# A change to a kernel

A Trainium2 kernel in raw Bass. Each change is traced through the code before it is run; then its result is given, and at the end why.

## The inputs

From the reference program:

~~~python
kernel_name = 'mk_rec_standalone_d1_rec_r8_9e02f9'
_drawn_inputs = setup_inputs
def setup_inputs(seed: int=0):
    np.random.seed(seed)
    _w = jnp.asarray
    def _rec_inputs():
        import jax
        import jax.numpy as jnp
        _rk = jax.random.key(seed)
        r_input_data = jax.random.uniform(jax.random.fold_in(_rk, 1), (512, 12500), jnp.float32, 0.0, 1)
        return r_input_data
    r_input_data = _rec_inputs()
    def _L0_rec_setup():
        import jax, jax.numpy as jnp
        import numpy as np
        B, N_DIMS, EMBED_DIM = (1024, 12500, 16)
        H1, H2 = (128, 64)
        def _xavier(key, shape):
            fan_in, fan_out = (shape[-1], shape[-2] if len(shape) > 1 else shape[-1])
            lim = jnp.sqrt(6.0 / (fan_in + fan_out)).astype(jnp.float32)
            return jax.random.uniform(key, shape, jnp.float32, -lim, lim)
        key = jax.random.key(seed)
        ks = jax.random.split(key, 9)
        input_data = jax.random.uniform(ks[0], (B, N_DIMS), jnp.float32)
        W_lin = _xavier(ks[1], (1, N_DIMS))
        b_lin = jnp.zeros((1,), jnp.float32)
        factors = _xavier(ks[2], (N_DIMS, EMBED_DIM))
        W1 = _xavier(ks[3], (H1, EMBED_DIM))
        b1 = jnp.zeros((H1,), jnp.float32)
        W2 = _xavier(ks[4], (H2, H1))
        b2 = jnp.zeros((H2,), jnp.float32)
        W3 = _xavier(ks[5], (1, H2))
        b3 = jnp.zeros((1,), jnp.float32)
        return {'input_data': input_data, 'W_lin': W_lin, 'b_lin': b_lin, 'factors': factors, 'W1': W1, 'b1': b1, 'W2': W2, 'b2': b2, 'W3': W3, 'b3': b3}
    _L0_rec_all = _L0_rec_setup()
    _L0_rec_in = {k: v for k, v in _L0_rec_all.items() if k in ('W_lin', 'b_lin', 'factors', 'W1', 'b1', 'W2', 'b2', 'W3', 'b3')}
    del _L0_rec_all
    return {'r_input_data': r_input_data, 'L0_rec_W_lin': _L0_rec_in['W_lin'], 'L0_rec_b_lin': _L0_rec_in['b_lin'], 'L0_rec_factors': _L0_rec_in['factors'], 'L0_rec_W1': _L0_rec_in['W1'], 'L0_rec_b1': _L0_rec_in['b1'], 'L0_rec_W2': _L0_rec_in['W2'], 'L0_rec_b2': _L0_rec_in['b2'], 'L0_rec_W3': _L0_rec_in['W3'], 'L0_rec_b3': _L0_rec_in['b3']}
def setup_inputs(seed=0):
    import zlib
    import numpy as np
    out = dict(_drawn_inputs(seed))
    spreads = {'L0_rec_b1': (0.0, 0.8), 'L0_rec_b2': (0.0, 2.0)}
    factors = {'L0_rec_W2': 4.205,
     'r_input_data': 3.761,
     'L0_rec_W_lin': 8.0,
     'L0_rec_factors': 4.932,
     'L0_rec_W1': 7.117}
    for name, (base, spread) in spreads.items():
        noise = np.random.default_rng([zlib.crc32(name.encode()), seed]).standard_normal(out[name].shape)
        drawn = base * np.exp(spread * noise) if base else spread * noise
        out[name] = jnp.asarray(drawn.astype(out[name].dtype))
    for name, factor in factors.items():
        out[name] = (out[name] * factor).astype(out[name].dtype)
    return out
~~~

## The kernel

This version passes the check below.

~~~python
from contextlib import ExitStack
import concourse.bass as bass
from concourse import mybir
F32 = mybir.dt.float32
BF16 = mybir.dt.bfloat16
ALU = mybir.AluOpType
ACT = mybir.ActivationFunctionType
AX_X = mybir.AxisListType.X
P = 128
B = 512
D = 12500
E = 16
H1, H2 = 128, 64
QUAD = 32
TILES = P // QUAD
BLOCK = B // TILES
HALF = B // 2
CHUNKS = -(-D // P)
LAST_ROWS = D - (CHUNKS - 1) * P
W = E + 1
ROWS = W + 1
GROUP = TILES
XW = GROUP * B
ROW = XW + GROUP * W
RING = 4
LAPS = 6
GROUPS = LAPS * RING
assert GROUPS * GROUP + 2 == CHUNKS
ENDS = (P, LAST_ROWS)
SQUARES = ((0, XW // 2), (XW // 2, XW))
EARLY = RING - 1
C_W1 = 0
C_W2 = C_W1 + H1
C_W3 = C_W2 + H2
C_B2 = C_W3 + 2
C_SUMS = C_B2 + 1
C_A = C_SUMS + 2
C_B = C_A + 1
C_PAIR = C_B + 1
C_END = C_PAIR + TILES
C_ALL = C_END + 2 * W
ONE_LIN, ONE = 30, 31
def build(nc, groups, end0, end1, params, out):
    with ExitStack() as ctx:
        def sb(name, shape, dt=F32):
            return ctx.enter_context(nc.sbuf_tensor(name, shape, dt))
        def psum(name, shape):
            return ctx.enter_context(nc.psum_tensor(name, shape, F32))
        def sem(name):
            return ctx.enter_context(nc.semaphore(name))
        xw = sb("xw", [P, RING, ROW])
        sq = sb("sq", [P, RING, XW])
        fsq = sb("fsq", [P, RING, GROUP * E])
        gz = sb("gz", [P, RING, GROUP * ROWS])
        xe = sb("xe", [P, 2, B])
        sqe = sb("sqe", [P, 2, B])
        fsqe = sb("fsqe", [P, 2, E])
        ge = sb("ge", [P, 2])
        par = sb("par", [P, C_ALL])
        pick = sb("pick", [QUAD, P], BF16)
        ones = sb("ones", [QUAD, B], BF16)
        zeros = sb("zeros", [QUAD, B], BF16)
        warm = sb("warm", [P, 1])
        emb_sb = sb("emb_sb", [P, B])
        h1_sb = sb("h1_sb", [P, B])
        h2_sb = sb("h2_sb", [P, HALF])
        line = sb("line", [P, BLOCK])
        s2 = sb("s2", [P, BLOCK])
        sig = sb("sig", [P, BLOCK])
        y = sb("y", [P, BLOCK])
        emb = psum("emb", [P, B])
        h2 = psum("h2", [P, B])
        h1 = [psum(f"h1_{q}", [P, B]) for q in range(TILES)]
        sums = psum("sums", [P, B])
        fin = psum("fin", [P, B])
        loaded = [sem(f"loaded{r}") for r in range(RING)]
        end_loaded = [sem(f"end_loaded{t}") for t in range(2)]
        par_loaded = sem("par_loaded")
        cleared = sem("cleared")
        inits_set = sem("inits_set")
        act_squared = sem("act_squared")
        dve_squared = sem("dve_squared")
        embedded = sem("embedded")
        squares_used = sem("squares_used")
        fsq_done = sem("fsq_done")
        g_done = sem("g_done")
        end_fsq = sem("end_fsq")
        end_g = sem("end_g")
        emb_copied = [sem(f"emb_copied{q}") for q in range(TILES)]
        h1_done = sem("h1_done")
        h1_relu = [sem(f"h1_relu{q}") for q in range(TILES)]
        h2_done = sem("h2_done")
        h2_relu = sem("h2_relu")
        sums_done = sem("sums_done")
        line_done = sem("line_done")
        s2_done = sem("s2_done")
        fin_done = sem("fin_done")
        sig_done = sem("sig_done")
        y_done = sem("y_done")
        stored = sem("stored")
        def factors(r):
            return xw[:, r, XW:ROW].rearrange("p (c k) -> p c k", k=W)[:, :, 0:E]
        def quarter(q):
            return slice(q * BLOCK, (q + 1) * BLOCK)
        def squares_weights(r, c):
            return gz[:, r, c * ROWS:(c + 1) * ROWS]
        h2_bank = (h2, emb)
        def pair(k):
            return slice(k * BLOCK, (k + 1) * BLOCK)
        b2 = par[:, C_B2:C_B2 + 1]
        block = ctx.enter_context(nc.Block())
        @block.sync
        def _(sp):
            for n in range(GROUPS):
                if n >= RING:
                    sp.wait_ge(embedded, n - RING + 1)
                    sp.wait_ge(act_squared, n - RING + 2)
                    sp.wait_ge(dve_squared, n - RING + 2)
                sp.dma_start(xw[:, n % RING, :], groups[n]).then_inc(loaded[n % RING], 16)
                if n == 0:
                    sp.dma_start(par[:, :], params).then_inc(par_loaded, 16)
            for t, end in enumerate((end0, end1)):
                sp.dma_start(xe[0:ENDS[t], t, :], end).then_inc(end_loaded[t], 16)
            sp.wait_ge(y_done, 1)
            sp.dma_start(out.rearrange("(q b) -> q b", b=BLOCK), y[::QUAD, :]).then_inc(stored, 16)
            sp.wait_ge(stored, 16)
        @block.gpsimd
        def _(pool):
            nc.gpsimd.memset(pick[:, :], 0.0).then_inc(cleared, 1)
            nc.gpsimd.memset(ones[:, :], 0.0).then_inc(cleared, 1)
            nc.gpsimd.memset(zeros[:, :], 0.0).then_inc(inits_set, 1)
            pool.wait_ge(cleared, 2)
            nc.gpsimd.memset(pick[0:1, ONE_LIN:ONE + 1], 1.0).then_inc(inits_set, 1)
            nc.gpsimd.memset(ones[0:1, :], 1.0).then_inc(inits_set, 1)
            nc.gpsimd.memset(sq[:, RING - 1, 0:XW // 2], 0.0).then_inc(act_squared, 1)
            nc.gpsimd.memset(sq[:, RING - 1, XW // 2:XW], 0.0).then_inc(dve_squared, 1)
            nc.gpsimd.memset(gz[:, :, :], 0.0).then_inc(squares_used, EARLY)
        @block.scalar
        def _(act):
            nc.scalar.activation(warm[:, :], nc.const_aps.tensor(0.0, (P, 1), F32), ACT.Sigmoid)
            a, b = SQUARES[0]
            with act.Fori(0, LAPS) as lap:
                for r in range(RING):
                    act.wait_ge(loaded[r], (lap + 1) * 16)
                    act.wait_ge(squares_used, lap * RING + r + 1)
                    nc.scalar.activation(sq[:, r, a:b], xw[:, r, a:b], ACT.Square).then_inc(act_squared, 1)
            for t, rows in enumerate(ENDS):
                act.wait_ge(end_loaded[t], 16)
                nc.scalar.activation(sqe[0:rows, t, 0:HALF], xe[0:rows, t, 0:HALF], ACT.Square).then_inc(act_squared, 1)
            act.wait_ge(embedded, GROUPS + 2)
            for q in range(TILES):
                nc.scalar.copy(emb_sb[:, quarter(q)], emb[:, quarter(q)]).then_inc(emb_copied[q], 1)
            for q in (2, 3):
                act.wait_ge(h1_done, q + 1)
                nc.scalar.activation(h1_sb[:, quarter(q)], h1[q][:, 0:BLOCK], ACT.Relu).then_inc(h1_relu[q], 1)
            act.wait_ge(par_loaded, 16)
            act.wait_ge(h2_done, 4)
            nc.scalar.activation(h2_sb[:, pair(1)], h2_bank[1][:, 0:BLOCK], ACT.Relu, bias=b2).then_inc(h2_relu, 1)
            act.wait_ge(fin_done, 1)
            nc.scalar.activation(sig[:, :], fin[:, 0:BLOCK], ACT.Sigmoid).then_inc(sig_done, 1)
        @block.vector
        def _(dve):
            def factor_squares(dst, f):
                return nc.vector.scalar_tensor_tensor(out=dst, in0=f, scalar=-0.5, in1=f, op0=ALU.mult, op1=ALU.mult)
            def square(dst, src):
                nc.vector.tensor_tensor(dst, src, src, ALU.mult).then_inc(dve_squared, 1)
            dve.wait_ge(par_loaded, 16)
            end_factors = par[:, C_END:C_ALL].rearrange("p (c k) -> p c k", k=W)[:, :, 0:E]
            factor_squares(fsqe[:, :, :], end_factors).then_inc(end_fsq, 1)
            dve.wait_ge(end_fsq, 1)
            nc.vector.tensor_reduce(ge[:, :], fsqe[:, :, :], AX_X, ALU.add).then_inc(end_g, 1)
            a, b = SQUARES[1]
            with dve.Fori(0, LAPS) as lap:
                for r in range(RING):
                    dve.wait_ge(loaded[r], (lap + 1) * 16)
                    dve.wait_ge(squares_used, lap * RING + r + 1)
                    slot = fsq[:, r, :].rearrange("p (c k) -> p c k", k=E)
                    factor_squares(slot, factors(r)).then_inc(fsq_done, 1)
                    square(sq[:, r, a:b], xw[:, r, a:b])
                    dve.wait_ge(fsq_done, lap * RING + r + 1)
                    sums_at = gz[:, r, :].rearrange("p (c k) -> p c k", k=ROWS)[:, :, W]
                    nc.vector.tensor_reduce(sums_at, slot, AX_X, ALU.add).then_inc(g_done, 1)
            for t, rows in enumerate(ENDS):
                dve.wait_ge(end_loaded[t], 16)
                square(sqe[0:rows, t, HALF:B], xe[0:rows, t, HALF:B])
            for q in (0, 1):
                dve.wait_ge(h1_done, q + 1)
                nc.vector.tensor_scalar(h1_sb[:, quarter(q)], h1[q][:, 0:BLOCK], 0.0, None, ALU.max).then_inc(h1_relu[q], 1)
            dve.wait_ge(sums_done, 1)
            nc.vector.tensor_scalar(line[:, :], sums[:, 0:BLOCK], par[:, C_A:C_A + 1], par[:, C_B:C_B + 1],
                                    ALU.mult, ALU.add).then_inc(line_done, 1)
            dve.wait_ge(line_done, 1)
            nc.vector.tensor_tensor(s2[:, :], sums[:, 0:BLOCK], line[:, :], ALU.mult).then_inc(s2_done, 1)
            dve.wait_ge(h2_done, 2)
            nc.vector.tensor_scalar(h2_sb[:, pair(0)], h2_bank[0][:, 0:BLOCK], b2, 0.0, ALU.add, ALU.max).then_inc(h2_relu, 1)
            dve.wait_ge(sig_done, 1)
            nc.vector.tensor_scalar(y[:, :], sig[:, :], 5.0, 0.5, ALU.mult, ALU.add).then_inc(y_done, 1)
        @block.tensor
        def _(pe):
            def add(acc, weights, data):
                return nc.tensor.matmul(acc, weights, data, start=False, stop=True, skip_group_check=True)
            pe.wait_ge(inits_set, 3)
            nc.tensor.matmul(emb[:, :], pick[:, :], ones[:, :], start=True, stop=True)
            for acc in (sums, fin):
                nc.tensor.matmul(acc[:, 0:BLOCK], zeros[:, 0:P], zeros[:, 0:BLOCK], start=True, stop=True)
            def emb_products(r):
                for c in range(GROUP):
                    last = add(emb[QUAD * c:QUAD * c + W, :], xw[:, r, XW + c * W:XW + (c + 1) * W],
                               xw[:, r, c * B:(c + 1) * B])
                return last
            def square_products(r):
                for c in range(GROUP):
                    last = add(emb[QUAD * c:QUAD * c + ROWS, :], squares_weights(r, c), sq[:, r, c * B:(c + 1) * B])
                return last
            pe.wait_ge(squares_used, EARLY)
            with pe.Fori(0, LAPS) as lap:
                for r in range(RING):
                    pe.wait_ge(act_squared, lap * RING + r + 1)
                    pe.wait_ge(dve_squared, lap * RING + r + 1)
                    pe.wait_ge(g_done, lap * RING + r)
                    square_products((r - 1) % RING).then_inc(squares_used, 1)
                    pe.wait_ge(loaded[r], (lap + 1) * 16)
                    emb_products(r).then_inc(embedded, 1)
            def column(c):
                return par[:, c:c + 1]
            def by_quarters(acc, width, weights, data, rows=P):
                for q in range(TILES):
                    last = add(acc[QUAD * q:QUAD * q + width, quarter(q)], weights[0:rows, :], data[0:rows, quarter(q)])
                return last
            def row_product(acc, weights, data, width=1):
                for q in range(TILES):
                    last = add(acc[QUAD * q:QUAD * q + width, 0:BLOCK], weights(q), data(q))
                return last
            def quarters(t):
                return lambda q: t[:, quarter(q)]
            pe.wait_ge(par_loaded, 16)
            for t, rows in enumerate(ENDS):
                pe.wait_ge(end_loaded[t], 16)
                by_quarters(emb, W, par[:, C_END + t * W:C_END + (t + 1) * W], xe[:, t, :], rows).then_inc(embedded, 1)
            def group_squares(c):
                row_product(fin, lambda q: squares_weights(RING - 1, c)[:, W:ROWS],
                            lambda q: sq[:, RING - 1, c * B + q * BLOCK:c * B + (q + 1) * BLOCK])
            def second_layer(q):
                pe.wait_ge(h1_relu[q], 1)
                rows = slice(q % 2 * H2, (q % 2 + 1) * H2)
                nc.tensor.matmul(h2_bank[q // 2][rows, 0:BLOCK], par[:, C_W2:C_W2 + H2], h1_sb[:, quarter(q)],
                                 start=True, stop=True).then_inc(h2_done, 1)
            pe.wait_ge(act_squared, GROUPS + 1)
            pe.wait_ge(dve_squared, GROUPS + 1)
            pe.wait_ge(g_done, GROUPS)
            group_squares(0)
            group_squares(1)
            for q in range(TILES):
                pe.wait_ge(emb_copied[q], 1)
                nc.tensor.matmul(h1[q][:, 0:BLOCK], par[:, C_W1:C_W1 + H1], emb_sb[:, quarter(q)],
                                 start=True, stop=True).then_inc(h1_done, 1)
            row_product(sums, lambda q: par[:, C_SUMS:C_SUMS + 2], quarters(emb_sb), 2).then_inc(sums_done, 1)
            group_squares(2)
            second_layer(0)
            second_layer(1)
            group_squares(3)
            second_layer(2)
            second_layer(3)
            pe.wait_ge(end_g, 1)
            for t, rows in enumerate(ENDS):
                pe.wait_ge(act_squared, GROUPS + t + 2)
                pe.wait_ge(dve_squared, GROUPS + t + 2)
                row_product(fin, lambda q: ge[0:rows, t:t + 1], lambda q: sqe[0:rows, t, quarter(q)])
            pe.wait_ge(s2_done, 1)
            row_product(fin, lambda q: par[:, C_PAIR + q:C_PAIR + q + 1], lambda q: s2[:, :])
            pe.wait_ge(h2_relu, 2)
            row_product(fin, lambda q: par[:, C_W3 + q % 2:C_W3 + q % 2 + 1],
                        lambda q: h2_sb[:, pair(q // 2)]).then_inc(fin_done, 1)
def kernel(r_input_data, L0_rec_W_lin, L0_rec_b_lin, L0_rec_factors, L0_rec_W1, L0_rec_b1,
           L0_rec_W2, L0_rec_b2, L0_rec_W3, L0_rec_b3):
    import numpy as np
    import concourse.bacc as bacc
    from concourse.bass_utils import run_bass_kernel_spmd
    xt = np.asarray(r_input_data).T
    weights = np.concatenate([np.asarray(L0_rec_factors), np.asarray(L0_rec_W_lin).T], axis=1)
    full = GROUPS * GROUP * P
    groups = np.concatenate([
        xt[:full].reshape(GROUPS, GROUP, P, B).transpose(0, 2, 1, 3).reshape(GROUPS, P, XW),
        weights[:full].reshape(GROUPS, GROUP, P, W).transpose(0, 2, 1, 3).reshape(GROUPS, P, GROUP * W)], axis=2)
    end0, end1 = np.ascontiguousarray(xt[full:full + P]), np.ascontiguousarray(xt[full + P:])
    params = np.zeros((P, C_ALL), np.float32)
    for q in range(0, P, QUAD):
        params[q:q + E, C_W1:C_W1 + H1] = np.asarray(L0_rec_W1).T
        params[q:q + E, C_SUMS] = 1
        params[q + E:q + ROWS, C_SUMS + 1] = 1
        params[q, C_A] = 0.5
        params[q + 1, C_B] = 1
        params[q:q + 2, C_PAIR + q // QUAD] = 1
    params[ONE, C_W1:C_W1 + H1] = np.asarray(L0_rec_b1)
    params[:, C_W2:C_W2 + H2] = np.asarray(L0_rec_W2).T
    for h in range(2):
        params[h * H2:(h + 1) * H2, C_W3 + h] = np.asarray(L0_rec_W3)[0]
        params[h * H2:(h + 1) * H2, C_B2] = np.asarray(L0_rec_b2)
    params[ONE_LIN, C_SUMS + 1] = np.asarray(L0_rec_b_lin)[0]
    params[ONE, C_SUMS + 1] = np.asarray(L0_rec_b3)[0]
    for t in range(2):
        end = weights[full + t * P:full + (t + 1) * P]
        params[:len(end), C_END + t * W:C_END + (t + 1) * W] = end
    nc = bacc.Bacc("TRN2", target_bir_lowering=False, num_devices=1)
    arrays = {"groups": groups, "end0": end0, "end1": end1, "params": params}
    args = [nc.dram_tensor(name, a.shape, F32, kind="ExternalInput").ap() for name, a in arrays.items()]
    args.append(nc.dram_tensor("out", (B,), F32, kind="ExternalOutput").ap())
    build(nc, *args)
    return run_bass_kernel_spmd(nc, [arrays], core_ids=[0]).results[0]["out"]
~~~

## The check

Each version is built for the chip and then run in the instruction-level simulator with its race detector on. The run must end, and the outputs must be finite and agree with the reference within bounds. A version can fail by a data race, a semaphore race, a deadlock, NaN or inf, wrong values, a read of memory that it has not written, or a refusal by the build. The simulator fills memory that was never written with NaN and refuses most reads of bytes that still belong to an earlier tile.

## Change 1, to the kernel above

~~~diff
--- before.py
+++ after.py
@@ -134,7 +134,8 @@
             nc.gpsimd.memset(ones[0:1, :], 1.0).then_inc(inits_set, 1)
             nc.gpsimd.memset(sq[:, RING - 1, 0:XW // 2], 0.0).then_inc(act_squared, 1)
             nc.gpsimd.memset(sq[:, RING - 1, XW // 2:XW], 0.0).then_inc(dve_squared, 1)
-            nc.gpsimd.memset(gz[:, :, :], 0.0).then_inc(squares_used, EARLY)
+            nc.gpsimd.memset(gz[:, 0:EARLY, :], 0.0).then_inc(squares_used, EARLY)
+            nc.gpsimd.memset(gz[:, EARLY, :], 0.0).then_inc(g_done, 1)
         @block.scalar
         def _(act):
             nc.scalar.activation(warm[:, :], nc.const_aps.tensor(0.0, (P, 1), F32), ACT.Sigmoid)
@@ -217,7 +218,7 @@
                 for r in range(RING):
                     pe.wait_ge(act_squared, lap * RING + r + 1)
                     pe.wait_ge(dve_squared, lap * RING + r + 1)
-                    pe.wait_ge(g_done, lap * RING + r)
+                    pe.wait_ge(g_done, lap * RING + r + 1)
                     square_products((r - 1) % RING).then_inc(squares_used, 1)
                     pe.wait_ge(loaded[r], (lap + 1) * 16)
                     emb_products(r).then_inc(embedded, 1)
@@ -247,7 +248,7 @@
                                  start=True, stop=True).then_inc(h2_done, 1)
             pe.wait_ge(act_squared, GROUPS + 1)
             pe.wait_ge(dve_squared, GROUPS + 1)
-            pe.wait_ge(g_done, GROUPS)
+            pe.wait_ge(g_done, GROUPS + 1)
             group_squares(0)
             group_squares(1)
             for q in range(TILES):
~~~

### Trace

1. The hunks, in order.
   - Hunk 1 (gpsimd): the single memset of `gz[:, :, :]` with `squares_used` +3 is split. `gz[:, 0:EARLY, :]` (slots 0 to 2) carries `squares_used` +3, and `gz[:, EARLY, :]` (slot 3, 4*18 = 72 columns) carries `g_done` +1.
   - Hunk 2 (tensor loop): the wait on `g_done` goes from `lap * RING + r` to that plus 1.
   - Hunk 3 (tensor tail): the wait on `g_done` goes from 24 to 25.

2. Operands. `gz` is [128, 4, 72] F32 in SBUF. `gz[:, 0:3, :]` is [128, 3, 72] and `gz[:, 3, :]` is [128, 72]. Both start at partition 0, inside the tensor, and a GpSimd memset of SBUF is an existing form here. The two pieces together cover all the old bytes, and no space is added.

3. Totals on `g_done`. DVE adds one per group, 24 in all, and GpSimd now adds one, giving 25. The tail wait of 25 therefore needs every increment and is exact. In the loop, trip n (n = 4*lap + r) waits for n+1. Trip 0 wants 1, a middle trip n = 12 wants 13, and the last, n = 23, wants 24. If the GpSimd increment is among them, these mean n reduces plus the slot 3 clear, which is what `square_products((r - 1) % RING)` reads.

4. Can it deadlock? Trip 0 needs `act_squared` 1, `dve_squared` 1 and `g_done` 1, and GpSimd supplies all three without waiting on PE. Trip n needs reduces 0 to n-1. Reduce k waits for `squares_used` at k+1, and PE has brought that to 3+n before trip n, so k+1 <= n is satisfied. The counts leave no cycle.

5. Who guards slots 0 to 2? DVE writes `sums_at` in `gz[:, 0, :]` after `squares_used` >= 1, which at first only the slots 0 to 2 memset can supply, in one jump to 3. The clear of those slots precedes the reduces. The older pieces `sq[:, RING - 1, ...]` stand before that memset in the same GpSimd queue, and PE also has `pe.wait_ge(squares_used, EARLY)`. For them the arrangement is as before.

6. Who guards slot 3? PE at trip 0 executes `square_products(3)`, reading `gz[:, 3, ...]`. Its only guard is `g_done` >= 1, since `squares_used` >= 3 now fires on the memset before the slot 3 clear. Must that one unit come from GpSimd? The other producer is DVE's `tensor_reduce(sums_at, ...)` with `.then_inc(g_done, 1)`. For r = 0 it waits for `par_loaded`, `end_fsq`, `loaded[0]` >= 16, `squares_used` >= 1 and `fsq_done` >= 1. None of these depends on the slot 3 memset. `squares_used` reaches 3 when the earlier memset completes, and from there DVE and GpSimd run with nothing between them.

7. The alternative schedule by hand: the slots 0 to 2 clear completes, `squares_used` = 3. DVE does its squares and reduce 0, `g_done` = 1. PE's wait for 1 passes while the slot 3 clear is unfinished, and the matmul weights come from uncleared bytes. Trip 1 is open too: the wait for 2 can be met by reduces 0 and 1, because reduce 1 needs only `squares_used` >= 2. Trip 2's wait for 3 can be met by reduces 0, 1 and 2 (that last needs 3, already there). A `g_done` wait for 1 therefore has two different increments that can meet it.

8. Does timing hide it? The slot 3 memset is 72 columns, while DVE must await a large DMA and run two passes first, so the simulated order likely has GpSimd first and values would be right. That is a likelihood, not an order: the engines run separate streams synchronised only by semaphores, as the Trainium skill's architecture overview puts it. A race detector judges ordering, not luck.

9. Was the passing version of this shape? `act_squared` also has two producers, GpSimd and ACT. There ACT's first square waits for `squares_used` >= 1, raised by a GpSimd memset behind the `act_squared` one in the queue, so the first unit is tied to GpSimd. `h2_relu` also has two producers, but its wait of 2 takes both units. `g_done` has neither protection: its GpSimd increment comes after the one that releases DVE.

10. Weighing. Shapes, totals and progress hold. The fault is the ambiguous `g_done` wait at the first trips. The unordered read of `gz` slot 3 is its consequence, hence a data race is the secondary reading. The forecast is that the check reports a semaphore race on `g_done`.

Verdict before the run: it fails with a semaphore race (chance of passing: 6 in 100).

### Result

The version failed with a semaphore race.

~~~text
SemaphoreRace: DVE (I-232) increments semaphore 114:g_done from 1 to 2 and is not ordered after PE (I-294)'s wait for it >= 1, which can be met by Pool (I-153) (incremented it to 1) and also by this update: on hardware the wait may pass after either.
~~~

## Why change 1 failed

Another version passed the same check. Against the failing version:

~~~diff
--- before.py
+++ after.py
@@ -170,6 +170,7 @@
             factor_squares(fsqe[:, :, :], end_factors).then_inc(end_fsq, 1)
             dve.wait_ge(end_fsq, 1)
             nc.vector.tensor_reduce(ge[:, :], fsqe[:, :, :], AX_X, ALU.add).then_inc(end_g, 1)
+            dve.wait_ge(g_done, 1)
             a, b = SQUARES[1]
             with dve.Fori(0, LAPS) as lap:
                 for r in range(RING):
~~~

The change makes `g_done` a semaphore with two producers. Pool adds one by `nc.gpsimd.memset(gz[:, EARLY, :], 0.0).then_inc(g_done, 1)`, and DVE adds one per `tensor_reduce(sums_at, ...)`. PE's first-trip wait is now for 1 and is meant to be Pool's clear of slot 3.

DVE's first reduce needs `squares_used` >= 1, and the preceding Pool memset supplies that. Nothing makes DVE wait for the slot 3 clear. In the run Pool came first (0 to 1), then DVE took it from 1 to 2, unordered after PE's wait. Either update could have satisfied the wait. By the code I-232 is the first reduce's increment.

In the passing kernel one memset cleared all of `gz` before raising `squares_used`, and only DVE raised `g_done`.

The repair, `dve.wait_ge(g_done, 1)` ahead of the loop, stands before every DVE increment of `g_done`. Only Pool can meet it, so `lap * RING + r + 1` then really means the clear plus the reduces. It is a cure.

A chip could be harmed (not run). PE could read uncleared slot 3 weights; `sq` there is zero, so finite leftovers vanish, but NaN or inf patterns would not. A very late clear could also wipe slot 3 sums. The deciding rule, that a wait must not be satisfiable by different unordered increments, comes from the message.

The trace in hindsight. The forecast was right. Step 6 decided it, by finding that DVE's first reduce depends on nothing that Pool does after the slots 0 to 2 memset. Step 7 turned that into a wait for 1 with two possible producers. The result settles the doubt in step 8: in the simulated run Pool did increment first, and the checker still objected. The separate data race that step 10 ranks second is not reported; it has the same cause, and the added DVE wait removes it too, so the passing version does not have it.

To carry over. When a change gives an existing counting semaphore a second producing engine and raises the waits by one, check that the other producer cannot increment before the new one has. Here that was done by a wait on the new increment ahead of the other engine's first.
